# A change to a kernel

A Trainium2 kernel in Tile for eight cores. Each change is traced through the code before it is run; then its result is given, and at the end why.

## The inputs

From the reference program:

~~~python
kernel_name = 'mk_prb_d1_jaxref_r4_0bb327'
_drawn_inputs = setup_float32
def setup_float32(seed: int=0):
    np.random.seed(seed)
    _w = jnp.asarray
    def _L0_attn_setup():
        import jax, jax.numpy as jnp
        import numpy as np
        H = 16
        SEG = 512
        DIL = 8
        BLOCK_M = 64
        key = jax.random.key(0)
        k1, k2, k3 = jax.random.split(key, 3)
        B, M, D = (2, 2048, 256)
        x = jax.random.normal(k1, (B, M, D), dtype=jnp.float32)
        Wqkv = jax.random.normal(k2, (3 * D, D), dtype=jnp.float32) * 0.02
        Wout = jax.random.normal(k3, (D, D), dtype=jnp.float32) * 0.02
        return {'x': x, 'Wqkv': Wqkv, 'Wout': Wout}
    _L0_attn_in = _L0_attn_setup()
    def _L0_ffn_setup():
        import jax, jax.numpy as jnp
        import numpy as np
        HIDDEN = 256
        INTER = 1024
        key = jax.random.key(0)
        k1, k2, k3, k4, k5 = jax.random.split(key, 5)
        hidden_states = jax.random.normal(k1, (4, 512, HIDDEN), dtype=jnp.float32)
        W1 = jax.random.normal(k2, (HIDDEN, INTER), dtype=jnp.float32) * (1.0 / np.sqrt(HIDDEN))
        b1 = jax.random.normal(k3, (INTER,), dtype=jnp.float32) * 0.02
        W2 = jax.random.normal(k4, (INTER, HIDDEN), dtype=jnp.float32) * (1.0 / np.sqrt(INTER))
        b2 = jax.random.normal(k5, (HIDDEN,), dtype=jnp.float32) * 0.02
        return {'hidden_states': hidden_states, 'W1': W1, 'b1': b1, 'W2': W2, 'b2': b2}
    _L0_ffn_in = _L0_ffn_setup()
    _d = {'L0_attn_x': _L0_attn_in['x'], 'L0_attn_Wqkv': _L0_attn_in['Wqkv'], 'L0_attn_Wout': _L0_attn_in['Wout'], 'L0_ffn_W1': _L0_ffn_in['W1'], 'L0_ffn_b1': _L0_ffn_in['b1'], 'L0_ffn_W2': _L0_ffn_in['W2'], 'L0_ffn_b2': _L0_ffn_in['b2']}
    _x0 = _d['L0_attn_x']
    _d['L0_attn_x'] = jax.random.normal(jax.random.fold_in(jax.random.key(0), 1), (16, 1024, 256), dtype=_x0.dtype)
    del _x0
    return _d
def setup_float32(seed=0):
    import zlib
    import numpy as np
    out = dict(_drawn_inputs(seed))
    spreads = {}
    factors = {'L0_attn_Wqkv': 5.357, 'L0_attn_Wout': 5.332, 'L0_ffn_b1': 4.93, 'L0_ffn_b2': 3.541}
    for name, (base, spread) in spreads.items():
        noise = np.random.default_rng([zlib.crc32(name.encode()), seed]).standard_normal(out[name].shape)
        drawn = base * np.exp(spread * noise) if base else spread * noise
        out[name] = jnp.asarray(drawn.astype(out[name].dtype))
    for name, factor in factors.items():
        out[name] = (out[name] * factor).astype(out[name].dtype)
    return out
def setup_inputs():
    return {k: jnp.asarray(v).astype(jnp.bfloat16) for k, v in setup_float32(0).items()}
~~~

## The kernel

This version passes the check below.

~~~python
import numpy as np
import ml_dtypes
import concourse.bass as bass
import concourse.tile as tile
from concourse import mybir
from concourse.libnrt import ArmIdentity, get_dma_mask_from_physical
BF = mybir.dt.bfloat16
F32 = mybir.dt.float32
ACT = mybir.ActivationFunctionType
ALU = mybir.AluOpType
AX = mybir.AxisListType
NSEG = 4
NJ = 4
D = 256
INTER = 1024
PA = {ArmIdentity(k, n=128).logical: ArmIdentity(k, n=128).pa for k in range(128)}
ORDER = """
vbd:G warm:A bn_0_0:D bn_0_2:D rs_0_0:A wqt_0:P0 wqt_1:P1 xn_0_1:D rs_0_2:A xn_0_0:D wqe_1:A
xt_0_0:P2 xn_0_3:D xn_0_2:D wqe_0:A wqt_2:P3 bn_1_0:D xt_0_1:P1 xte_0_0:A b1t:P0 xte_0_1:A b1e:D
bn_1_2:D f1a_0_0:P2 wqe_2:A kk_0:P0 f1_0_6:P1 kke_0:A rs_1_0:G qq_0_1:P3 bn_2_0:D f1e_0_6:A
f1_0_0:P f1_0_2:P0 qqe_0_1:A f1_0_4:P1 f1e_0_0:A xn_1_3:G sc_0_1_0:P0 xn_1_1:D sc_0_1_1:P1
f1e_0_4:A f1_0_5:P3 xn_1_2:D xn_1_0:D f1e_0_2:A mx_0_1_0:D f1a_0_1:P2 rs_2_0:G xt_1:P1 f1e_0_5:A
qq_0_0:P0 xte_1:A mx_0_1_1:D rd_2_2:G f1_0_3:P3 f1_0_1:P xn_2_3:G qqe_0_0:A f1_1_1:P1 sb_0_1_0:D
f1e_0_1:A f1_1_5:P0 f1e_0_3:A xn_2_2:G f1_1_0:P2 sb_0_1_1:D f1e_1_1:A kk_1:P3 sc_0_0_1:P0
kke_1:A xn_2_1:G f1e_1_5:A f1_1_6:P1 bn_3_0:D f1e_1_0:A f1_1_2:P3 f1_1_4:P0 f1e_1_6:A xn_2_0:G
f1e_1_2:A sc_0_0_0:P1 f1e_1_4:D vv_0:P2 ex_0_1_0:A kb_1:G mx_0_0_1:D xt_2:P1 rd_2_1:G qq_1_0:P3
vve_0:A rs_3_0:G xte_2:A f1_1_7:P0 mx_0_0_0:D qq_1_1:P2 qqe_1_0:A f1_2_3:P1 sb_0_0_1:D xn_3_1:G
qqe_1_1:A qq_2_1:P3 f1e_2_3:A qq_2_0:P2 sb_0_0_0:D f1e_1_7:A xk_2:G sc_1_1_1:P0 qqe_2_0:A
kk_2:P1 xn_3_2:G vv_2:P0 qqe_2_1:A mx_1_1_1:D sc_1_1_0:P1 kke_2:A vve_2:A wot:P2 xn_3_3:G
ex_0_1_1:A f1_2_0:P3 mx_1_1_0:D f1_0_7:P1 woe:A f2_0_0_0:P0 rd_1_0:G sb_1_1_1:D f1e_0_7:A
f2_0_1_0:P kb_2:G ex_0_0_1:A f1_2_6:P2 xn_3_0:G sb_1_1_0:D f1_1_3:P1 f1e_2_0:A f2_0_1_1:P
f1e_2_6:A rd_1_1:G f1e_1_3:D sc_2_1_1:P0 sc_2_1_0:P1 ex_0_0_0:A xt_3:P3 rd_2_0:G mx_2_1_1:D
rd_3_3:G ad_0_1:P2 xte_3:A f1_2_5:P1 mx_2_1_0:D xk_1:G f2_0_0_1:P ln_0_1:A rd_3_2:G ad_0_0:P3
f1e_2_5:A sb_2_1_1:D f1_2_4:P2 rd_0_0:G ln_0_0:A an_0_0:P1 rd_2_3:G f1e_2_4:A sb_2_1_0:D
qq_3_1:P3 rd_1_3:G re_0_0:A f1_3_4:P2 rd_3_0:G qqe_3_1:A nm_0_0:D sc_1_0_1:P0 f1e_3_4:A xk_3:G
sc_1_0_0:P1 an_0_1:P3 mx_1_0_0:D re_0_1:A kk_3:P1 rd_0_3:G f2_0_2_0:P2 kke_3:A ex_1_1_1:A
f2_0_3_0:P rd_0_1:G mx_1_0_1:D f2_0_2_1:P kb_3:G ex_2_1_1:A f1_3_0:P1 rd_1_2:G nm_0_1:D
f2_0_3_1:P f1e_3_0:A rd_3_1:G sb_1_0_1:D op_0_1:P f1_2_2:P3 ex_1_1_0:A rd_0_2:G f1_3_1:P1
sb_1_0_0:D f1e_2_2:A op_0_0:P op_0_3:P op_0_2:P f1e_3_1:A fi_0_0:D vv_1:P3 ex_1_0_0:A
sc_2_0_0:P0 fi_0_1:D sc_2_0_1:P1 f2_1_0_0:P1 mx_2_0_0:D vve_1:A f2_1_0_1:P ex_1_0_1:A f1_2_1:P0
mx_2_0_1:D ad_1_1:P2 f1e_2_1:A ad_1_0:P3 f2_1_1_0:P ln_1_0:A sb_2_0_0:D qq_3_0:P0 re_1_0:A
f2_1_1_1:P ln_1_1:A sb_2_0_1:D an_1_0:P3 qqe_3_0:A f1_3_7:P2 re_1_1:A nm_1_0:D an_1_1:P0
f1e_3_7:A sc_3_1_1:P0 nm_1_1:D sc_3_1_0:P1 ex_2_0_0:A f2_1_2_0:P3 mx_3_1_0:D op_1_0:P f2_1_2_1:P
ex_2_1_0:A op_1_1:P mx_3_1_1:D f1_2_7:P2 ex_2_0_1:A f2_1_3_0:P fi_1_0:D f2_1_3_1:P f1e_2_7:A
sb_3_1_0:D ad_2_1:P0 ad_2_0:P1 an_2_1:P2 ln_2_0:A op_1_2:P sb_3_1_1:D op_1_3:P ln_2_1:A
f2_2_2_0:P1 re_2_1:A an_2_0:P0 fi_1_1:D sc_3_0_1:P1 re_2_0:A sc_3_0_0:P0 nm_2_1:D vv_3:P3
f2_2_2_1:P mx_3_0_0:D vve_3:A ex_3_1_0:A f1_3_2:P2 f2_2_0_0:P3 nm_2_0:D f1e_3_2:A f2_2_3_0:P
mx_3_0_1:D ex_3_1_1:A f2_2_3_1:P op_2_2:P f1_3_6:P0 sb_3_0_0:D op_2_3:P f1e_3_6:A ad_3_1:P2
fi_2_1:D f2_2_1_0:P ex_3_0_0:A op_2_1:P sb_3_0_1:D op_2_0:P f2_2_0_1:P ln_3_1:A f1_3_3:P0
ex_3_0_1:A f2_2_1_1:P f1e_3_3:D an_3_1:P1 re_3_1:A fi_2_0:D ad_3_0:P2 f1_3_5:P0 ln_3_0:A
nm_3_1:D an_3_0:P3 f1e_3_5:D re_3_0:A f2_3_2_0:P0 nm_3_0:D f2_3_2_1:P op_3_2:P f2_3_1_0:P2
fi_3_2:D f2_3_1_1:P op_3_1:P f2_3_3_0:P1 fi_3_1:D op_3_3:P f2_3_3_1:P f2_3_0_0:P1 fi_3_3:D
f2_3_0_1:P op_3_0:P fi_3_0:D
"""
PE_SUB = []
WARM = 7
F1_HALVES = [(0, 0), (0, 1)]
SPLIT = 2
STORES = """
own_0_0 own_0_1 own_0_2 own_0_3 recv_0 recv_1 recv_2 recv_3 own_1_0 own_1_1 recv_4 own_1_2
own_1_3 recv_5 recv_6 recv_7 own_2_2 own_2_3 recv_8 recv_9 own_2_0 own_2_1 recv_10 recv_11
own_3_2 own_3_1 recv_12 own_3_3 recv_13 own_3_0 recv_14 recv_15 recv_16
"""
PO_POOLS = "spsp"
def input_shard_spec():
    return {"L0_attn_x": (("core_a", "core_b", "hbm"), None, None)}
def kernel(tc, ins, outs):
    nc = tc.nc
    x, Wqkv, Wout = ins["L0_attn_x"], ins["L0_attn_Wqkv"], ins["L0_attn_Wout"]
    W1, b1, W2, b2 = ins["L0_ffn_W1"], ins["L0_ffn_b1"], ins["L0_ffn_W2"], ins["L0_ffn_b2"]
    out = outs[0]
    xv = x.rearrange("b t d -> (b t) d").rearrange("(s j p) d -> s p j d", s=NSEG, j=NJ, p=128)
    ov = out.rearrange("b t d -> (b t) d").rearrange(
        "(r s j p) d -> s j p r d", r=8, s=NSEG, j=NJ, p=128)
    ident_d = nc.inline_tensor(np.eye(128, dtype=ml_dtypes.bfloat16), name="ident_c")
    p = np.arange(128)
    mask_np = np.stack([((p // 16) % 2 == 0), ((p // 16) % 2 == 1)], axis=1).astype(np.float32)
    mask_d = nc.inline_tensor(mask_np, name="mask_c")
    with (
        tc.sbuf_pool(name="const", bufs=1) as cp,
        tc.sbuf_pool(name="persist", bufs=1) as pp,
        tc.sbuf_pool(name="work", bufs=2) as wp,
        tc.psum_pool(name="ps_sc", bufs=1) as ps_sc,
        tc.psum_pool(name="ps_p", bufs=1) as ps_p,
    ):
        xs = [pp.tile([128, NJ, D], BF, name=f"x{s}") for s in range(NSEG)]
        ident = cp.tile([128, 128], BF, name="ident")
        mask = cp.tile([128, 2], F32, name="mask")
        wqkv_raw = cp.tile([128, 6, D], BF, name="wqkv_raw")
        wout_raw = cp.tile([128, 2, D], BF, name="wout_raw")
        w1 = cp.tile([128, 2, INTER], BF, name="w1")
        w2 = cp.tile([128, 8, D], BF, name="w2")
        b1r = cp.tile([8, 128], BF, name="b1r")
        b2b = cp.tile([128, D], BF, name="b2b")
        wqkv_v = Wqkv.rearrange("(c p) d -> p c d", p=128)
        nc.sync.dma_start(out=xs[0][:, 0:2], in_=xv[0][:, 0:2])
        nc.scalar.dma_start(out=xs[0][:, 2:4], in_=xv[0][:, 2:4])
        nc.sync.dma_start(out=wqkv_raw[:, 0:2], in_=wqkv_v[:, 0:2])
        nc.scalar.dma_start(out=ident[:], in_=ident_d[:, :])
        for e in (2, 4):
            nc.sync.dma_start(out=wqkv_raw[:, e:e + 2], in_=wqkv_v[:, e:e + 2])
        nc.sync.dma_start(out=xs[1][:], in_=xv[1])
        nc.sync.dma_start(out=b1r[:], in_=b1.rearrange("(c p) -> c p", p=128))
        nc.sync.dma_start(out=mask[:], in_=mask_d[:, :])
        w1_v = W1.rearrange("(c p) i -> p c i", p=128)
        for i in (0, 512):
            nc.sync.dma_start(out=w1[:, :, i:i + 512], in_=w1_v[:, :, i:i + 512])
        nc.sync.dma_start(out=xs[2][:], in_=xv[2])
        nc.sync.dma_start(out=xs[3][:], in_=xv[3])
        nc.sync.dma_start(out=wout_raw[:], in_=Wout.rearrange("(c p) d -> p c d", p=128))
        nc.sync.dma_start(out=w2[:], in_=W2.rearrange("(c p) d -> p c d", p=128))
        nc.sync.dma_start(out=b2b[:], in_=b2[:].partition_broadcast(128))
        vbd = pp.tile([128, NSEG, 8, 32], BF, name="vbd")
        wqkvT = cp.tile([128, 2, 3 * D], BF, name="wqkvT")
        woutT = cp.tile([128, 2, D], BF, name="woutT")
        b1T = cp.tile([128, 8], F32, name="b1T")
        rx = pp.tile([128, NSEG, 7, NJ, D], BF, name="rx")
        def per_seg(pool, shape, dt, name):
            return [pool.tile(shape, dt, name=f"{name}{s}") for s in range(NSEG)]
        sts = per_seg(pp, [128, NJ, 6], F32, "st")
        mvs = per_seg(pp, [128, NJ, 2], F32, "mv")
        lnvs = per_seg(pp, [128, NJ], F32, "lnv")
        rstds = per_seg(pp, [128, NJ], F32, "rstd")
        xns = per_seg(pp, [128, NJ, D], BF, "xn")
        xnTs = per_seg(pp, [128, 2, 512], BF, "xnT")
        qTs = per_seg(pp, [128, 2, 512], BF, "qT")
        kbds = per_seg(pp, [128, 2, 2, 64], BF, "kbd")
        xbs = per_seg(pp, [128, NJ, D], F32, "xb")
        hTs = per_seg(pp, [128, 8, 512], BF, "hT")
        atTs = qTs
        ofs = xns
        live = {}
        czs = [pp.tile([128, 4, 32], BF, name=f"cz{k}") for k in range(2)] if PE_SUB else []
        wz = xns[NSEG - 1][:].rearrange("p a b -> p (a b)")[:, 0:512]
        mhalf = cp.tile([128, NJ], F32, name="mhalf")
        eps_ln = cp.tile([128, 1], F32, name="eps_ln")
        eps_den = cp.tile([128, 1], F32, name="eps_den")
        onesbd = cp.tile([128, 32], BF, name="onesbd")
        ws = per_seg(pp, [128, 8, 512], BF, "w")
        sds = [pp.tile([128, 1024], BF, name=f"sd{k}") for k in range(4 if PE_SUB else 5)]
        sds.append(wqkv_raw[:].rearrange("p a b -> p (a b)")[:, 0:1024])
        free_sd = list(range(len(sds)))
        def wtile(s):
            return ws[s]
        E = mybir.EngineType
        by_letter = {"P": nc.tensor, "A": nc.scalar, "D": nc.vector, "G": nc.gpsimd}
        banks = [ps_p.tile([128, 512], F32, name=f"p{k}") for k in range(4)]
        scs = [ps_sc.tile([128, 2, 512], F32, name=f"sc{k}") for k in range(2)]
        slot = [0]
        def bank(shape, dt):
            t = banks[slot[0]][:] if dt is F32 else banks[slot[0]][:].bitcast(dt)
            t = t[:, 0:int(np.prod(shape[1:]))]
            return t if len(shape) == 2 else t.rearrange("p (a b) -> p a b", a=shape[1])
        def copy(eng, dst, src):
            (nc.scalar.copy if eng is nc.scalar else nc.vector.tensor_copy)(dst, src)
        def xk(s, dc):
            return xnTs[s][:, dc].rearrange("p (k e) -> p k e", e=8)[:, :, 0]
        def u_warm(eng):
            nc.scalar.preload_act_table_set("natural_log_exp_and_others")
        def u_vbd(eng):
            nc.gpsimd.memset(vbd[:], 0.0)
            nc.gpsimd.memset(onesbd[:], 0.0)
            nc.gpsimd.memset(onesbd[0:64, 0:16], 1.0)
            nc.gpsimd.memset(onesbd[64:128, 16:32], 1.0)
            if PE_SUB:
                for cz in czs:
                    nc.gpsimd.memset(cz[:], 0.0)
        def u_wqt(eng, part):
            e0, e1 = ((0, 2), (2, 4), (4, 6))[part]
            pt = live["wq", part] = bank([128, 2, (e1 - e0) * 128], BF)
            for dc in range(2):
                for ec in range(e0, e1):
                    nc.tensor.transpose(pt[:, dc, (ec - e0) * 128:(ec - e0 + 1) * 128],
                                        wqkv_raw[:, ec, dc * 128:(dc + 1) * 128], ident[:])
        def u_wqe(eng, part):
            e0, e1 = ((0, 2), (2, 4), (4, 6))[part]
            copy(eng, wqkvT[:, :, e0 * 128:e1 * 128], live["wq", part][:])
        def u_b1t(eng):
            live["b1"] = bank([128, 8], BF)
            nc.tensor.transpose(live["b1"][:], b1r[:], ident[0:8, 0:8])
        def u_b1e(eng):
            copy(eng, b1T[:], live["b1"][:])
        def u_wot(eng):
            pt = live["wo"] = bank([128, 2, D], BF)
            for dc in range(2):
                for ec in range(2):
                    nc.tensor.transpose(pt[:, dc, ec * 128:(ec + 1) * 128],
                                        wout_raw[:, ec, dc * 128:(dc + 1) * 128], ident[:])
        def u_woe(eng):
            copy(eng, woutT[:], live["wo"][:])
        def u_bn(eng, s, a):
            b = a + 2 if s < 2 else NJ
            for j in range(a, b):
                nc.vector.bn_stats(sts[s][:, j, :], xs[s][:, j, :])
            for j in range(a, b):
                nc.vector.bn_aggr(mvs[s][:, j, :], sts[s][:, j, :])
        def u_rs(eng, s, a):
            b = a + 2 if s == 0 else NJ
            if eng is nc.scalar:
                nc.scalar.activation(lnvs[s][:, a:b], mvs[s][:, a:b, 1], ACT.Ln, bias=eps_ln[:])
                nc.scalar.activation(rstds[s][:, a:b], lnvs[s][:, a:b], ACT.Exp, scale=-0.5)
            else:
                nc.gpsimd.tensor_scalar(lnvs[s][:, a:b], mvs[s][:, a:b, 1], 1e-5, None, ALU.add)
                nc.gpsimd.tensor_tensor(rstds[s][:, a:b], lnvs[s][:, a:b], mhalf[:, a:b], ALU.pow)
        def u_xn(eng, s, j):
            eng.tensor_scalar(xns[s][:, j, :], xs[s][:, j, :], mvs[s][:, j, 0:1],
                              rstds[s][:, j:j + 1], ALU.subtract, ALU.mult)
        def u_rd(eng, s, j):
            nc.gpsimd.tensor_tensor(xbs[s][:, j, :], xs[s][:, j, :], b2b[:], ALU.add)
        def u_xt(eng, s, h=None):
            j0, j1 = (0, NJ) if h is None else (2 * h, 2 * h + 2)
            pt = live["xt", s, h] = bank([128, 2, (j1 - j0) * 128], BF)
            for j in range(j0, j1):
                for dc in range(2):
                    nc.tensor.transpose(pt[:, dc, (j - j0) * 128:(j - j0 + 1) * 128],
                                        xns[s][:, j, dc * 128:(dc + 1) * 128], ident[:])
        def u_xte(eng, s, h=None):
            dst = xnTs[s][:] if h is None else xnTs[s][:, :, h * 256:(h + 1) * 256]
            copy(eng, dst, live["xt", s, h][:])
        def u_kk(eng, s):
            pk = live["kk", s] = bank([128, 2, 64], F32)
            for c in range(2):
                for dc in range(2):
                    nc.tensor.matmul(pk[:, c, :], wqkvT[:, dc, D + c * 128:D + (c + 1) * 128],
                                     xk(s, dc), start=(dc == 0), stop=(dc == 1))
        def u_kke(eng, s):
            pk = live["kk", s]
            if s > 0:
                kr = live["kr", s] = wp.tile([128, 2, 64], BF, name="kr")
                copy(eng, kr[:], pk[:])
                return
            for h2 in range(2):
                if eng is nc.scalar:
                    eng.activation(kbds[s][:, :, h2, :], pk[:], ACT.Copy, scale=mask[:, h2:h2 + 1])
                else:
                    eng.tensor_scalar(kbds[s][:, :, h2, :], pk[:], mask[:, h2:h2 + 1], None, ALU.mult)
        def u_kb(eng, s):
            nc.gpsimd.tensor_tensor(kbds[s][:], live["kr", s][:].unsqueeze(2).broadcast_to([128, 2, 2, 64]),
                                    mask[:].unsqueeze(1).unsqueeze(3).broadcast_to([128, 2, 2, 64]), ALU.mult)
        def u_qq(eng, s, c):
            pq = live["qq", s, c] = bank([128, 512], F32)
            for dc in range(2):
                nc.tensor.matmul(pq[:], wqkvT[:, dc, c * 128:(c + 1) * 128], xnTs[s][:, dc, :],
                                 start=(dc == 0), stop=(dc == 1))
        def u_qqe(eng, s, c):
            copy(eng, qTs[s][:, c, :], live["qq", s, c][:])
        def u_xk(eng, s):
            live["xk", s] = wp.tile([128, 2, 128], BF, name="xk")
            for h2 in range(2):
                eng.tensor_copy(live["xk", s][:, :, 64 * h2:64 * h2 + 64],
                                xnTs[s][:].rearrange("p c (k e) -> p c k e", e=8)[:, :, :, 0])
        def u_vv(eng, s):
            pv = live["vv", s] = bank([128, 8, 32], F32)
            for dc in range(2):
                if s > 0:
                    nc.tensor.matmul(pv[:].rearrange("p a b -> p (a b)"), live["xk", s][:, dc, :],
                                     wqkvT[:, dc, 2 * D:3 * D], start=(dc == 0), stop=(dc == 1))
                    continue
                for h2 in range(2):
                    nc.tensor.matmul(pv[64 * h2:64 * h2 + 64].rearrange("p a b -> p (a b)"), xk(s, dc),
                                     wqkvT[:, dc, 2 * D:3 * D], start=(dc == 0), stop=(dc == 1))
        def u_vve(eng, s):
            pv = live["vv", s]
            copy(eng, vbd[0:64, s, :, 0:16], pv[0:64, :, 0:16])
            copy(eng, vbd[64:128, s, :, 16:32], pv[64:128, :, 16:32])
        def blocks(sc):
            return sc[:].rearrange("p h (n m) -> p (h n) m", m=64)
        def u_sc(eng, s, c, h):
            sc = live["sc", s, c, h] = scs[slot[0]]
            for k in range(2):
                rows = slice(64 * h + 32 * k, 64 * h + 32 * k + 32)
                nc.tensor.matmul(sc[:, k, :], kbds[s][rows, c].rearrange("p a b -> p (a b)"),
                                 qTs[s][rows, c, :], start=True, stop=(s, c, h) not in PE_SUB)
        def u_mx(eng, s, c, h):
            if (s, c, h) in PE_SUB:
                cm = live["mx", s, c, h] = czs[PE_SUB.index((s, c, h)) % 2]
                dst = cm[:, 2 * h:2 * h + 2, 0:8]
                src = live["sc", s, c, h][:].rearrange("p h (n m) -> p h n m", m=64)
            else:
                cm = live["mx", s, c, h] = wp.tile([128, 16], F32, name="cm", bufs=4)
                dst, src = cm[:], blocks(live["sc", s, c, h])
            nc.vector.tensor_reduce(dst, src, AX.X, ALU.max)
        def u_ct(eng, s, c, h):
            pt = live["ct", s, c, h] = bank([128, 128], BF)
            nc.tensor.transpose(pt[:], live["mx", s, c, h][:].rearrange("p a b -> p (a b)"), ident[:])
        def u_cte(eng, s, c, h):
            cT = live["cT", s, c, h] = wp.tile([128, 128], BF, name="cT", bufs=2)
            rows = slice(64 * h, 64 * h + 64)
            copy(eng, cT[rows, :], live["ct", s, c, h][rows, :])
        def u_cs(eng, s, c, h):
            for k in range(2):
                rows = slice(64 * h + 32 * k, 64 * h + 32 * k + 32)
                nc.tensor.matmul(live["sc", s, c, h][:, k, :], live["cT", s, c, h][rows, :], ind[rows, :],
                                 start=False, stop=True)
        def u_sb(eng, s, c, h):
            live["sd", s, c, h] = free_sd.pop(0)
            sd = live["sb", s, c, h] = sds[live["sd", s, c, h]]
            nc.vector.tensor_tensor(sd[:, 0:1024].rearrange("p (n m) -> p n m", m=64), blocks(live["sc", s, c, h]),
                                    live["mx", s, c, h][:].unsqueeze(2).broadcast_to([128, 16, 64]),
                                    ALU.subtract)
        def u_ex(eng, s, c, h):
            g = c * 4 + 2 * h
            src = (live["sc", s, c, h][:].rearrange("p k m -> p (k m)") if (s, c, h) in PE_SUB
                   else live["sb", s, c, h][:, 0:1024])
            nc.scalar.activation(wtile(s)[:, g:g + 2, :].rearrange("p a b -> p (a b)"), src, ACT.Exp, scale=0.25)
            if (s, c, h) not in PE_SUB:
                free_sd.append(live["sd", s, c, h])
        def u_an(eng, s, c):
            pn = live["an", s, c] = bank([128, 512], F32)
            for k in range(4):
                nc.tensor.matmul(pn[32 * k:32 * k + 32, :], vbd[:, s, 4 * c + k, :], wtile(s)[:, 4 * c + k, :],
                                 start=True, stop=True)
        def u_ad(eng, s, c):
            pd = live["ad", s, c] = bank([128, 512], F32)
            for k in range(4):
                nc.tensor.matmul(pd[32 * k:32 * k + 32, :], onesbd[:], wtile(s)[:, 4 * c + k, :],
                                 start=True, stop=True)
        def u_ln(eng, s, c):
            rec = live["re", s, c] = wp.tile([128, 512], F32, name="rec", bufs=3)
            nc.scalar.activation(rec[:], live["ad", s, c][:], ACT.Ln, bias=eps_den[:])
        def u_re(eng, s, c):
            rec = live["re", s, c]
            nc.scalar.activation(rec[:], rec[:], ACT.Exp, scale=-1.0)
        def u_nm(eng, s, c):
            nc.vector.tensor_tensor(atTs[s][:, c, :], live["an", s, c][:], live["re", s, c][:], ALU.mult)
        def f1_part(s, i, cols):
            for dc in range(2):
                nc.tensor.matmul(live["f1", s, i][:, cols], w1[:, dc, i * 128:(i + 1) * 128], xnTs[s][:, dc, cols],
                                 start=(dc == 0), stop=(dc == 1))
        def u_f1a(eng, s, i):
            live["f1", s, i] = bank([128, 512], F32)
            f1_part(s, i, slice(0, 256))
        def u_f1(eng, s, i):
            if (s, i) in F1_HALVES:
                f1_part(s, i, slice(256, 512))
                return
            live["f1", s, i] = bank([128, 512], F32)
            f1_part(s, i, slice(0, 512))
        def u_f1e(eng, s, i):
            ph = live["f1", s, i]
            if eng is nc.scalar:
                eng.activation(hTs[s][:, i, :], ph[:], ACT.Relu, bias=b1T[:, i:i + 1])
            else:
                eng.tensor_scalar(hTs[s][:, i, :], ph[:], b1T[:, i:i + 1], 0.0, ALU.add, ALU.max)
        def alone(s, j):
            return s == NSEG - 1
        def po(s, j):
            if alone(s, j):
                return live["po", s, j]
            return live["po", s, j // 2][:, j % 2, :]
        def group(s, j, n_mm):
            key = ("grp", s, j if alone(s, j) else j // 2)
            units_left = live.get(key, 3 if alone(s, j) else 6)
            first = key not in live
            live[key] = units_left - 1
            return [(first and k == 0, units_left == 1 and k == n_mm - 1) for k in range(n_mm)]
        def u_f2(eng, s, j, half):
            if half == 0 and alone(s, j):
                live["po", s, j] = (scs[slot[0]][:, 0, 0:D] if PO_POOLS[j] == "s"
                                    else bank([128, D], F32)[:])
            elif half == 0 and j % 2 == 0:
                live["po", s, j // 2] = bank([128, 2, D], F32)
            for k, (start, stop) in enumerate(group(s, j, 4)):
                i = 4 * half + k
                nc.tensor.matmul(po(s, j), hTs[s][:, i, j * 128:(j + 1) * 128], w2[:, i, :],
                                 start=start, stop=stop)
        def u_op(eng, s, j):
            for dc, (start, stop) in enumerate(group(s, j, 2)):
                nc.tensor.matmul(po(s, j), atTs[s][:, dc, j * 128:(j + 1) * 128], woutT[:, dc, :],
                                 start=start, stop=stop)
        def u_fi(eng, s, j):
            if s == NSEG - 1:
                nc.vector.tensor_tensor(ofs[s][:, j, :], po(s, j), xbs[s][:, j, :], ALU.add)
            else:
                js = slice(j * 2, j * 2 + 2)
                nc.vector.tensor_tensor(ofs[s][:, js, :], live["po", s, j][:], xbs[s][:, js, :], ALU.add)
        units = {k[2:]: f for k, f in list(locals().items()) if k.startswith("u_")}
        done = []
        with tc.manual_schedule(engines={E.PE, E.Activation, E.DVE, E.Pool}):
            nc.vector.memset(wz, 0.0)
            nc.gpsimd.memset(mhalf[:], -0.5)
            nc.gpsimd.memset(eps_ln[:], 1e-5)
            nc.gpsimd.memset(eps_den[:], 1e-10)
            pz = scs[0]
            def keep_warm(n):
                for k in range(n):
                    nc.tensor.matmul(pz[:, k % 2, :], wz[:, 0:128], wz, start=True, stop=True)
            keep_warm(WARM)
            for unit in ORDER.split():
                name, letter = unit.split(":")
                letter, slot[0] = letter[0], int(letter[1:] or 0)
                kind, *idx = name.split("_")
                units[kind](by_letter[letter], *map(int, idx))
                if name == "xt_0_1":
                    keep_warm(1)
                if kind == "fi":
                    done.append(tuple(map(int, idx)))
        pieces = []
        for n, (s, j) in enumerate(done):
            cuts = SPLIT if n == len(done) - 1 else 1
            for a in [j] if s == NSEG - 1 else [2 * j, 2 * j + 1]:
                for q in range(cuts):
                    pieces.append((s, a, q * 128 // cuts, (q + 1) * 128 // cuts))
        with tc.collective(replica_groups=[list(range(8))], shared_outs=[rx[:]], sems=len(pieces)) as cc:
            for arm in tc.SwitchCoreId([mybir.EngineType.Pool, mybir.EngineType.SP], n=128):
                r = arm.logical % 8
                base = arm.logical - r
                me = PA[arm.logical]
                if r == 0:
                    total = 0
                    for q in range(1, 8):
                        total += bin(get_dma_mask_from_physical(PA[base + q].phys, me.phys)).count("1")
                    cc.wait_entry_barrier(synchronizes=[rx[:]])
                    for store in STORES.split():
                        kind, *idx = store.split("_")
                        if kind == "own":
                            s, j = map(int, idx)
                            nc.sync.dma_start(out=ov[s, j][:, 0], in_=ofs[s][:, j])
                            continue
                        k = int(idx[0])
                        s, j, p0, p1 = pieces[k]
                        cc.wait_inc(cc.sems[k], total, acquire=[rx[p0:p1, s, :, j]])
                        nc.sync.dma_start(out=ov[s, j][p0:p1, 1:8], in_=rx[p0:p1, s, :, j])
                else:
                    dst = PA[base]
                    for k, (s, j, p0, p1) in enumerate(pieces):
                        cc.remote_dma(rx[p0:p1, s, r - 1, j], ofs[s][p0:p1, j], remote_sem=cc.sems[k],
                                      pid=dst.pnc, routing_id=dst.rid,
                                      dma_engine_mask=get_dma_mask_from_physical(me.phys, dst.phys))
~~~

## The check

Each version is built for the chip and then run in the instruction-level simulator with its race detector on. The run must end, and the outputs must be finite and agree with the reference within bounds. A version can fail by a data race, a semaphore race, a deadlock, NaN or inf, wrong values, a read of memory that it has not written, or a refusal by the build. The simulator fills memory that was never written with NaN and refuses most reads of bytes that still belong to an earlier tile. Tile gives a tile its slot at its first write; tiles of one tag take their slots in the order in which the code first writes them, while other ready work may be reordered; a deadlock over slots is found when the kernel is built.

## Change 1, to the kernel above

~~~diff
--- before.py
+++ after.py
@@ -15,51 +15,51 @@
 INTER = 1024
 PA = {ArmIdentity(k, n=128).logical: ArmIdentity(k, n=128).pa for k in range(128)}
 ORDER = """
-vbd:G warm:A bn_0_0:D bn_0_2:D rs_0_0:A wqt_0:P0 wqt_1:P1 xn_0_1:D rs_0_2:A xn_0_0:D wqe_1:A
-xt_0_0:P2 xn_0_3:D xn_0_2:D wqe_0:A wqt_2:P3 bn_1_0:D xt_0_1:P1 xte_0_0:A b1t:P0 xte_0_1:A b1e:D
-bn_1_2:D f1a_0_0:P2 wqe_2:A kk_0:P0 f1_0_6:P1 kke_0:A rs_1_0:G qq_0_1:P3 bn_2_0:D f1e_0_6:A
-f1_0_0:P f1_0_2:P0 qqe_0_1:A f1_0_4:P1 f1e_0_0:A xn_1_3:G sc_0_1_0:P0 xn_1_1:D sc_0_1_1:P1
-f1e_0_4:A f1_0_5:P3 xn_1_2:D xn_1_0:D f1e_0_2:A mx_0_1_0:D f1a_0_1:P2 rs_2_0:G xt_1:P1 f1e_0_5:A
-qq_0_0:P0 xte_1:A mx_0_1_1:D rd_2_2:G f1_0_3:P3 f1_0_1:P xn_2_3:G qqe_0_0:A f1_1_1:P1 sb_0_1_0:D
-f1e_0_1:A f1_1_5:P0 f1e_0_3:A xn_2_2:G f1_1_0:P2 sb_0_1_1:D f1e_1_1:A kk_1:P3 sc_0_0_1:P0
-kke_1:A xn_2_1:G f1e_1_5:A f1_1_6:P1 bn_3_0:D f1e_1_0:A f1_1_2:P3 f1_1_4:P0 f1e_1_6:A xn_2_0:G
-f1e_1_2:A sc_0_0_0:P1 f1e_1_4:D vv_0:P2 ex_0_1_0:A kb_1:G mx_0_0_1:D xt_2:P1 rd_2_1:G qq_1_0:P3
-vve_0:A rs_3_0:G xte_2:A f1_1_7:P0 mx_0_0_0:D qq_1_1:P2 qqe_1_0:A f1_2_3:P1 sb_0_0_1:D xn_3_1:G
-qqe_1_1:A qq_2_1:P3 f1e_2_3:A qq_2_0:P2 sb_0_0_0:D f1e_1_7:A xk_2:G sc_1_1_1:P0 qqe_2_0:A
-kk_2:P1 xn_3_2:G vv_2:P0 qqe_2_1:A mx_1_1_1:D sc_1_1_0:P1 kke_2:A vve_2:A wot:P2 xn_3_3:G
-ex_0_1_1:A f1_2_0:P3 mx_1_1_0:D f1_0_7:P1 woe:A f2_0_0_0:P0 rd_1_0:G sb_1_1_1:D f1e_0_7:A
-f2_0_1_0:P kb_2:G ex_0_0_1:A f1_2_6:P2 xn_3_0:G sb_1_1_0:D f1_1_3:P1 f1e_2_0:A f2_0_1_1:P
-f1e_2_6:A rd_1_1:G f1e_1_3:D sc_2_1_1:P0 sc_2_1_0:P1 ex_0_0_0:A xt_3:P3 rd_2_0:G mx_2_1_1:D
-rd_3_3:G ad_0_1:P2 xte_3:A f1_2_5:P1 mx_2_1_0:D xk_1:G f2_0_0_1:P ln_0_1:A rd_3_2:G ad_0_0:P3
-f1e_2_5:A sb_2_1_1:D f1_2_4:P2 rd_0_0:G ln_0_0:A an_0_0:P1 rd_2_3:G f1e_2_4:A sb_2_1_0:D
-qq_3_1:P3 rd_1_3:G re_0_0:A f1_3_4:P2 rd_3_0:G qqe_3_1:A nm_0_0:D sc_1_0_1:P0 f1e_3_4:A xk_3:G
-sc_1_0_0:P1 an_0_1:P3 mx_1_0_0:D re_0_1:A kk_3:P1 rd_0_3:G f2_0_2_0:P2 kke_3:A ex_1_1_1:A
-f2_0_3_0:P rd_0_1:G mx_1_0_1:D f2_0_2_1:P kb_3:G ex_2_1_1:A f1_3_0:P1 rd_1_2:G nm_0_1:D
-f2_0_3_1:P f1e_3_0:A rd_3_1:G sb_1_0_1:D op_0_1:P f1_2_2:P3 ex_1_1_0:A rd_0_2:G f1_3_1:P1
-sb_1_0_0:D f1e_2_2:A op_0_0:P op_0_3:P op_0_2:P f1e_3_1:A fi_0_0:D vv_1:P3 ex_1_0_0:A
-sc_2_0_0:P0 fi_0_1:D sc_2_0_1:P1 f2_1_0_0:P1 mx_2_0_0:D vve_1:A f2_1_0_1:P ex_1_0_1:A f1_2_1:P0
-mx_2_0_1:D ad_1_1:P2 f1e_2_1:A ad_1_0:P3 f2_1_1_0:P ln_1_0:A sb_2_0_0:D qq_3_0:P0 re_1_0:A
-f2_1_1_1:P ln_1_1:A sb_2_0_1:D an_1_0:P3 qqe_3_0:A f1_3_7:P2 re_1_1:A nm_1_0:D an_1_1:P0
-f1e_3_7:A sc_3_1_1:P0 nm_1_1:D sc_3_1_0:P1 ex_2_0_0:A f2_1_2_0:P3 mx_3_1_0:D op_1_0:P f2_1_2_1:P
-ex_2_1_0:A op_1_1:P mx_3_1_1:D f1_2_7:P2 ex_2_0_1:A f2_1_3_0:P fi_1_0:D f2_1_3_1:P f1e_2_7:A
-sb_3_1_0:D ad_2_1:P0 ad_2_0:P1 an_2_1:P2 ln_2_0:A op_1_2:P sb_3_1_1:D op_1_3:P ln_2_1:A
-f2_2_2_0:P1 re_2_1:A an_2_0:P0 fi_1_1:D sc_3_0_1:P1 re_2_0:A sc_3_0_0:P0 nm_2_1:D vv_3:P3
-f2_2_2_1:P mx_3_0_0:D vve_3:A ex_3_1_0:A f1_3_2:P2 f2_2_0_0:P3 nm_2_0:D f1e_3_2:A f2_2_3_0:P
-mx_3_0_1:D ex_3_1_1:A f2_2_3_1:P op_2_2:P f1_3_6:P0 sb_3_0_0:D op_2_3:P f1e_3_6:A ad_3_1:P2
-fi_2_1:D f2_2_1_0:P ex_3_0_0:A op_2_1:P sb_3_0_1:D op_2_0:P f2_2_0_1:P ln_3_1:A f1_3_3:P0
-ex_3_0_1:A f2_2_1_1:P f1e_3_3:D an_3_1:P1 re_3_1:A fi_2_0:D ad_3_0:P2 f1_3_5:P0 ln_3_0:A
-nm_3_1:D an_3_0:P3 f1e_3_5:D re_3_0:A f2_3_2_0:P0 nm_3_0:D f2_3_2_1:P op_3_2:P f2_3_1_0:P2
-fi_3_2:D f2_3_1_1:P op_3_1:P f2_3_3_0:P1 fi_3_1:D op_3_3:P f2_3_3_1:P f2_3_0_0:P1 fi_3_3:D
-f2_3_0_1:P op_3_0:P fi_3_0:D
+vbd:G warm:A bn_0_0:D bn_0_2:D rs_0_0:A wqt_0:P0 wqt_1:P1 xn_0_1:D rs_0_2:A xn_0_0:D wqe_0:A
+xt_0_0:P2 xn_0_2:D xn_0_3:D wqe_1:A bn_1_2:D xt_0_1:P3 xte_0_0:A wqt_2:P0 b1t:P1 xte_0_1:A
+bn_1_0:D f1a_0_0:P2 b1e:A wqe_2:A kk_0:P3 f1_0_5:P1 kke_0:D rs_1_0:G qq_0_1:P0 f1e_0_5:A
+bn_2_0:D f1_0_0:P f1_0_6:P3 qqe_0_1:A qq_0_0:P1 xn_1_2:G f1e_0_6:A sc_0_1_1:P0 qqe_0_0:A
+sc_0_1_0:P1 xn_1_1:D f1_0_7:P0 mx_0_1_0:D f1e_0_0:A xn_1_0:G f1_0_3:P3 f1e_0_7:A f1a_0_1:P1
+f1_0_4:P2 xn_1_3:D f1e_0_3:A mx_0_1_1:D rs_2_0:G xt_1:P0 f1e_0_4:A vv_0:P3 xte_1:A sb_0_1_0:D
+f1_0_2:P2 xn_2_0:G f1_0_1:P vve_0:A f1_1_6:P0 sb_0_1_1:D f1e_0_1:A xn_2_3:G kk_1:P3 f1e_0_2:A
+sc_0_0_0:P1 f1_1_3:P1 mx_0_0_0:D f1e_1_6:A qq_1_0:P2 xn_2_1:G kke_1:A f1e_1_3:A qq_1_1:P0
+bn_3_0:D ex_0_1_1:A f2_0_2_0:P3 xn_2_2:G sc_0_0_1:P0 qqe_1_1:A f1_1_0:P1 qqe_1_0:A mx_0_0_1:D
+rs_3_0:G xt_2:P0 f1e_1_0:A f1_1_5:P2 xte_2:A sb_0_0_0:D f1_1_7:P1 rd_2_3:G f2_0_2_1:P f1e_1_5:A
+kb_1:G sb_0_0_1:D f1_2_7:P0 f1e_1_7:A xn_3_1:G qq_2_0:P2 ex_0_0_0:A f1_2_1:P1 f1e_2_7:D rd_3_1:G
+ex_0_1_0:A sc_1_1_1:P1 qqe_2_0:D sc_1_1_0:P0 qq_2_1:P0 xn_3_0:G mx_1_1_0:D f1_1_1:P2 f1e_2_1:A
+f2_0_3_0:P qqe_2_1:A xn_3_2:G mx_1_1_1:D f1_2_0:P1 f1e_1_1:A f1_2_2:P0 ex_0_0_1:A rd_3_2:G
+sb_1_1_0:D f1_2_5:P2 xk_1:G f1e_2_0:A f2_0_3_1:P sb_1_1_1:D f1e_2_5:A xn_3_3:G sc_1_0_1:P0
+ad_0_0:P1 f1e_2_2:A f1_1_2:P2 mx_1_0_1:D ln_0_0:A rd_2_2:G wot:P0 f1e_1_2:A sc_1_0_0:P1 xk_2:G
+ad_0_1:P1 mx_1_0_0:D woe:A f1_2_4:P2 rd_3_3:G ln_0_1:A xt_3:P0 rd_2_0:G f1e_2_4:A sb_1_0_1:D
+kk_2:P1 kke_2:A xte_3:A f1_1_4:P2 kb_2:G sb_1_0_0:D f1_2_3:P1 rd_1_2:G f1e_1_4:A sc_2_0_1:P0
+rd_0_3:G f1e_2_3:A an_0_0:P0 mx_2_0_1:D an_0_1:P2 rd_3_0:G re_0_0:A sc_2_0_0:P1 f2_0_0_0:P1
+re_0_1:A rd_0_1:G nm_0_0:D f2_0_1_0:P ex_1_0_1:A rd_1_0:G nm_0_1:D qq_3_1:P0 xk_3:G mx_2_0_0:D
+ex_1_1_0:A op_0_3:P op_0_1:P rd_0_0:G f1_3_1:P2 qqe_3_1:A sb_2_0_1:D rd_0_2:G f2_0_1_1:P
+ex_1_0_0:A f2_0_0_1:P rd_1_3:G sb_2_0_0:D op_0_2:P f1e_3_1:A rd_1_1:G qq_3_0:P0 ex_1_1_1:A
+op_0_0:P rd_2_1:G f1_2_6:P2 fi_0_1:D qqe_3_0:A sc_2_1_1:P0 fi_0_0:D sc_2_1_0:P1 ad_1_0:P3
+f1e_2_6:A mx_2_1_1:D ad_1_1:P0 vv_1:P1 ln_1_0:A f2_1_0_0:P2 vve_1:A mx_2_1_0:D f1_3_5:P3
+ln_1_1:A f2_1_0_1:P f1e_3_5:A f1_3_4:P1 sb_2_1_1:D re_1_0:A kk_3:P0 f2_1_2_0:P3 f1e_3_4:A
+sb_2_1_0:D f2_1_3_0:P kke_3:A re_1_1:A kb_3:G an_1_1:P1 ex_2_1_1:A an_1_0:P0 nm_1_1:D
+sc_3_1_0:P0 sc_3_0_1:P1 f2_1_1_0:P nm_1_0:D ex_2_1_0:A f1_3_0:P1 mx_3_1_0:D f2_1_1_1:P f1e_3_0:A
+ad_2_1:P0 mx_3_0_1:D ex_2_0_0:A op_1_1:P op_1_0:P f1_3_7:P1 ln_2_1:A sb_3_1_0:D op_1_3:P
+f1e_3_7:A f2_1_2_1:P f1_3_2:P0 ex_2_0_1:A sb_3_0_1:D f2_1_3_1:P f1e_3_2:A vv_2:P1 fi_1_0:D
+op_1_2:P vve_2:A sc_3_0_0:P0 re_2_1:A fi_1_1:D sc_3_1_1:P1 ad_2_0:P0 an_2_1:P1 mx_3_1_1:D
+ln_2_0:A an_2_0:P2 f2_2_2_0:P3 re_2_0:A f2_2_3_0:P nm_2_1:D ex_3_1_0:A f2_2_0_0:P0 sb_3_1_1:D
+f2_2_0_1:P f2_2_1_0:P nm_2_0:D ex_3_1_1:A f2_2_1_1:P mx_3_0_0:D op_2_0:P op_2_1:P ex_3_0_1:A
+ad_3_1:P1 fi_2_0:D f2_2_2_1:P ln_3_1:A op_2_3:P sb_3_0_0:D f1_3_3:P2 re_3_1:A op_2_2:P vv_3:P0
+f1e_3_3:D f2_2_3_1:P ex_3_0_0:A f1_3_6:P1 fi_2_1:D vve_3:A ad_3_0:P2 f1e_3_6:D an_3_0:P0
+ln_3_0:A an_3_1:P3 f2_3_3_0:P1 nm_3_1:D re_3_0:A f2_3_2_0:P1 nm_3_0:D f2_3_2_1:P op_3_2:P
+op_3_3:P fi_3_2:D f2_3_3_1:P f2_3_0_0:P0 fi_3_3:D f2_3_0_1:P op_3_0:P f2_3_1_0:P2 fi_3_0:D
+op_3_1:P f2_3_1_1:P fi_3_1:D
 """
 PE_SUB = []
 WARM = 7
 F1_HALVES = [(0, 0), (0, 1)]
 SPLIT = 2
 STORES = """
-own_0_0 own_0_1 own_0_2 own_0_3 recv_0 recv_1 recv_2 recv_3 own_1_0 own_1_1 recv_4 own_1_2
-own_1_3 recv_5 recv_6 recv_7 own_2_2 own_2_3 recv_8 recv_9 own_2_0 own_2_1 recv_10 recv_11
-own_3_2 own_3_1 recv_12 own_3_3 recv_13 own_3_0 recv_14 recv_15 recv_16
+own_0_2 own_0_3 own_0_0 own_0_1 recv_0 recv_1 recv_2 recv_3 own_1_0 own_1_1 own_1_2 own_1_3
+recv_4 recv_5 recv_6 recv_7 own_2_0 own_2_1 recv_8 own_2_2 own_2_3 recv_9 recv_10 recv_11
+own_3_2 own_3_3 recv_12 own_3_0 recv_13 own_3_1 recv_14 recv_15 recv_16
 """
 PO_POOLS = "spsp"
 def input_shard_spec():
~~~

### Trace

1. The diff, in order.
   - `ORDER` is replaced throughout. This touches banks `p0`–`p3`, `scs[0..1]`, the `sds` list and the `wp` tags `cm`, `rec`, `kr` and `xk`. It also changes the in-order sequences of PE, ACT, DVE and Pool.
   - Some letters move: `kke_0`, `f1e_2_7` and `qqe_2_0` go to D, and `b1e` goes to A.
   - `STORES` is replaced. It touches the SP store order, `cc.sems[k]` and the `recv` indices.
   - Unchanged: `PE_SUB = []`, `WARM`, `F1_HALVES`, `SPLIT`, all tile shapes.

2. Are the moved letters legal? `kke_0:D` takes the `eng.tensor_scalar(... mask[:, h2:h2 + 1], None, ALU.mult)` branch, a VectorE read of PSUM. `qqe_2_0:D` becomes `tensor_copy`, and `f1e_2_7:D` takes the add/max branch. The Trainium skill's PSUM page lets VectorE and ScalarE read PSUM and bars GpSimd. No G unit reads a bank: `kb` reads `kr`, `xk` reads `xnTs`, `rd` reads SBUF. These close.

3. Is any bank overwritten before its reader, in program order?
   - First trips: p0 holds `wqt_0`, `wqe_0`, then `wqt_2`, `wqe_2`, then `qq_0_1`, `qqe_0_1`, then `f1_0_7`. p1 holds `wqt_1`, `wqe_1`, `b1t`, `b1e`, `f1_0_5`, `f1e_0_5`, `qq_0_0`, `qqe_0_0`, `f1a_0_1`. p2 holds `xt_0_0`, `xte_0_0`, `f1a_0_0`, `f1_0_0`, `f1e_0_0`, `f1_0_4`.
   - Middle: p3 takes `f2_0_2_0` (the pair `po[0,1]`) after `kke_1`, and nothing else is placed there until `fi_0_1`; `ad_1_0:P3` follows. p1 takes `f2_0_0_0` (`po[0,0]`) after `f1e_2_3` and is next written by `vv_1:P1`, after `fi_0_0`.
   - Last: `f2_3_3_0:P1` follows `f1e_3_6`. `f2_3_2_0:P1` lands in `scs[1]` after `sb_3_1_1`, `f2_3_0_0:P0` in `scs[0]` after `sb_3_0_0`, and `f2_3_1_0:P2` in p2 after `ln_3_0`.
   
   Every overwrite follows its reader in the text, so the values are not at risk here. Each such overwrite is, however, a wait of PE on the reader.

4. Do the accumulation groups close before they are read? `po[0,1]` has `f2_0_2_0`, `f2_0_2_1`, `f2_0_3_0`, `f2_0_3_1`, `op_0_3`, `op_0_2`: six, then `fi_0_1`. `po[0,0]` also has six, ending with `op_0_0`, then `fi_0_0`. `j=3` of segment 3 has `f2_3_3_0`, `op_3_3`, `f2_3_3_1`: three, then `fi_3_3`. Counts match `group`.

5. Does `free_sd` run dry? It starts with six entries. After `sb_0_1_0`, `sb_0_1_1`, `ex_0_1_1`, `sb_0_0_0`, `sb_0_0_1`, three are held; `ex_0_0_0`, `ex_0_1_0`, `ex_0_0_1` return them. Segment 1 peaks at four held after `sb_1_0_0`, and the `sb_2_1_0` point also reaches four. Entry 5 is `wqkv_raw`, first popped at `sb_1_1_1`, long after `wqt_2` read it. No exhaustion.

6. Tags of `wp`.
   - `cm` has `bufs=4`; at most two are outstanding.
   - `rec` has `bufs=3`. By `ln_1_1` only `rec` of (1,0) is live, since `nm_0_0` and `nm_0_1` precede; later pairs behave alike.
   - `kr` has two slots and is written by `kke_1`, `kke_2`, `kke_3`; `kb_1` precedes `kke_2` and `kb_2` precedes `kke_3`.
   - `xk` is `wp.tile([128, 2, 128], BF, name="xk")` with no `bufs`, so the pool's `bufs=2` holds.

7. Who holds the two `xk` slots? Writers in the new order are `xk_1:G`, `xk_2:G`, then `xk_3:G` just after `qq_3_1:P0`. Readers are `vv_1:P1` (after `ad_1_1:P0`), `vv_2:P1` (after `f1e_3_2`) and `vv_3`. So `xk_1` fills slot 0 and `xk_2` slot 1, and neither has been read when `xk_3` makes its first write. In the old order, `vv_2` came before `xk_1`, so only two were ever live; that property is gone. Is it only a stall, or a cycle? `xk_3` needs the release of `xk_1`, which needs `vv_1` to have run.

8. What does `vv_1` wait for? It writes p1, last holding `po[0,0]`, whose reader is `fi_0_0` on DVE:
   `live["po", s, j][:], xbs[s][:, js, :], ALU.add`.
   That instruction reads `xbs[0][:, 0:2]`, written by `rd_0_0` and `rd_0_1` on Pool. `rd_0_1` stands before `xk_3`. `rd_0_0:G` stands after it: the Pool sequence reads `rd_0_1`, `rd_1_0`, `xk_3`, `rd_0_0`, `rd_0_2`, `rd_1_3`, `rd_1_1`, `rd_2_1`, `kb_3`.

9. Can Pool pass over `xk_3`? The block is `tc.manual_schedule(engines={E.PE, E.Activation, E.DVE, E.Pool})`, so Pool's order is the written one, and the PSUM page calls GpSimdE's queue strict FIFO. The chain is therefore: `xk_3` waits on `vv_1` for a slot, `vv_1` waits on `fi_0_0` for p1, `fi_0_0` waits on `rd_0_0` for `xbs`, and `rd_0_0` sits behind `xk_3`. That is a closed cycle.

10. Does a second path exist that avoids it? Slot 1 is freed only by `vv_2`, later still on PE than `vv_1`. Independently, `ad_1_0:P3` comes before `vv_1` on PE and needs `fi_0_1`, which needs `rd_0_2`, also behind `xk_3`. Both routes lead back to the same wait, so no choice of slot opens the cycle.

11. Remaining: stores. `done` gives six pair entries (12 pieces) and four single ones, the last split in two: 17 pieces, matching `recv_0` to `recv_16`. The fi order in segment 3 is 2, 3, 0, 1, and the `own_3_*` stores follow it. This is sound.

12. Weighing: banks, groups, `sd` slots and stores hold. The third live `xk` in a two-slot tag, with `rd_0_0` and `rd_0_2` queued behind it, is a cycle on every schedule, since the order is fixed. It would be found over slots at build time, before any run. The forecast is a deadlock.

Verdict before the run: it deadlocks (chance of passing: 3 in 100).

### Result

The version deadlocked.

~~~text
concourse.bass_interp.DeadlockException: Deadlock detected!
Tile xk_572 (needed by I-573, InstTensorCopy from kernel.py::250) is waiting for a slot of tag 'xk' (without tag= or offset=, a tile's tag is its name) of pool 'work' (bufs=2); all of that tag's slots are held by xk_465, xk_497.
If the tiles on a line above must be live at the same time, raise bufs= for their tag or give some of them another tag.
Core 0, ins I-574, InstTensorCopy from kernel.py::250 deadlocked waiting for instruction I-573, InstTensorCopy from kernel.py::250 to start in instruction I-574
Core 0, ins I-582, InstTensorTensor from kernel.py::209 deadlocked waiting for instruction I-574, InstTensorCopy from kernel.py::250 to start in instruction I-582
Core 0, ins I-587, InstTensorTensor from kernel.py::209 deadlocked waiting for instruction I-582, InstTensorTensor from kernel.py::209 to start in instruction I-587
Core 0, ins I-597, InstTensorTensor from kernel.py::209 deadlocked waiting for instruction I-587, InstTensorTensor from kernel.py::209 to start in instruction I-597
Core 0, ins I-611, InstTensorTensor from kernel.py::376 deadlocked waiting for instruction I-587, InstTensorTensor from kernel.py::209 to complete in instruction I-611
Core 0, ins I-615, InstTensorTensor from kernel.py::376 deadlocked waiting for instruction I-582, InstTensorTensor from kernel.py::209 to complete in instruction I-615
Core 0, ins I-615, InstTensorTensor from kernel.py::376 deadlocked waiting for instruction I-611, InstTensorTensor from kernel.py::376 to start in instruction I-615
Core 0, ins I-618, InstMatmult from kernel.py::316 deadlocked wai
~~~

## Trying a fix

Steps 7 to 9 found this: xk_572 is the tile of `xk_3`, xk_465 and xk_497 those of `xk_1` and `xk_2`. The repair can let Pool run `rd_0_0` and `rd_0_2` first; moving `xk_3:G` behind `kb_3:G` does so without another slot of SBUF.

~~~diff
--- before.py
+++ after.py
@@ -34,5 +34,5 @@
 kk_2:P1 kke_2:A xte_3:A f1_1_4:P2 kb_2:G sb_1_0_0:D f1_2_3:P1 rd_1_2:G f1e_1_4:A sc_2_0_1:P0
 rd_0_3:G f1e_2_3:A an_0_0:P0 mx_2_0_1:D an_0_1:P2 rd_3_0:G re_0_0:A sc_2_0_0:P1 f2_0_0_0:P1
-re_0_1:A rd_0_1:G nm_0_0:D f2_0_1_0:P ex_1_0_1:A rd_1_0:G nm_0_1:D qq_3_1:P0 xk_3:G mx_2_0_0:D
+re_0_1:A rd_0_1:G nm_0_0:D f2_0_1_0:P ex_1_0_1:A rd_1_0:G nm_0_1:D qq_3_1:P0 mx_2_0_0:D
 ex_1_1_0:A op_0_3:P op_0_1:P rd_0_0:G f1_3_1:P2 qqe_3_1:A sb_2_0_1:D rd_0_2:G f2_0_1_1:P
 ex_1_0_0:A f2_0_0_1:P rd_1_3:G sb_2_0_0:D op_0_2:P f1e_3_1:A rd_1_1:G qq_3_0:P0 ex_1_1_1:A
@@ -40,5 +40,5 @@
 f1e_2_6:A mx_2_1_1:D ad_1_1:P0 vv_1:P1 ln_1_0:A f2_1_0_0:P2 vve_1:A mx_2_1_0:D f1_3_5:P3
 ln_1_1:A f2_1_0_1:P f1e_3_5:A f1_3_4:P1 sb_2_1_1:D re_1_0:A kk_3:P0 f2_1_2_0:P3 f1e_3_4:A
-sb_2_1_0:D f2_1_3_0:P kke_3:A re_1_1:A kb_3:G an_1_1:P1 ex_2_1_1:A an_1_0:P0 nm_1_1:D
+sb_2_1_0:D f2_1_3_0:P kke_3:A re_1_1:A kb_3:G xk_3:G an_1_1:P1 ex_2_1_1:A an_1_0:P0 nm_1_1:D
 sc_3_1_0:P0 sc_3_0_1:P1 f2_1_1_0:P nm_1_0:D ex_2_1_0:A f1_3_0:P1 mx_3_1_0:D f2_1_1_1:P f1e_3_0:A
 ad_2_1:P0 mx_3_0_1:D ex_2_0_0:A op_1_1:P op_1_0:P f1_3_7:P1 ln_2_1:A sb_3_1_0:D op_1_3:P
~~~

With `xk_3` behind `kb_3`, Pool reaches all `rd` units without waiting for its slot. `fi_0_0` and `fi_0_1` can run, then `vv_1` frees the first slot; `vv_3` still reads after `xk_3` is written. Three `xk` tiles share two slots, but each reuse now follows its reader in the text. The `cm`, `rec` and `kr` counts and the bank handovers also point backwards. What remains is a fault in the reordered schedule that the deadlock hid, which the recount makes unlikely. Chance of passing: 93 in 100.

The patched version passed the check.

The run confirms that, with `xk_3:G` behind `kb_3:G`, the schedule builds and the values, groups and stores of the change hold in the simulator; the patched version was not run on a chip. The patch cures the fault for the check. It gives up only the early place of `xk_3` beside `qq_3_1`. Placing `xk_3:G` after `rd_0_2:G` would also break the cycle; no run tested it.

## Why change 1 failed

The deciding rule is that a tile whose tag has all `bufs` slots held waits at its first write until a slot is released, and inside its region `manual_schedule` lets nothing behind that write on the same listed engine pass it. The rule comes from Tile's slot allocation and the fixed order of Pool. Before the change, `vv_2:P0` stood ahead of `xk_1:G`, so at most two `xk` tiles were live.

On a chip. The build stops while the instructions are being ordered, so no program exists and nothing reaches a chip.

The trace in hindsight. The forecast of a deadlock was right, and steps 7 to 9 decided it.

Recounting bears out the six `sds` entries with four held, at most two `cm` tiles outstanding, six matmul units per pair group and 17 pieces. The result settles step 9's question whether Pool could pass `xk_3`: it could not. The failing version never ran, so it did not test step 11's stores; the patched version keeps the same `fi` order and `STORES`, and its pass bears that step out.

To carry over. When a fixed issue order is replaced, count, at each first write of a tile of a rotating tag, how many earlier tiles of that tag still have a reader to come in the order. If they hold all `bufs` slots, follow what is queued behind the blocked write to see whether the readers that would free a slot depend on it.
